# A change to a kernel

A Trainium2 kernel in raw Bass. Each change is traced through the code before it is run; then its result is given, and at the end why.

## The inputs

From the reference program:

~~~python
kernel_name = 'mk_xattn_ffn_d1_seqx_r8_ed7b4d'
~~~

The reference program's inputs, by name, type and shape:

~~~text
x: float32 [2, 512, 128]
ctx_1024: float32 [2, 32, 128]
L0_xattn_Wq: float32 [128, 128]
L0_xattn_bq: float32 [128]
L0_xattn_Wk: float32 [128, 128]
L0_xattn_bk: float32 [128]
L0_xattn_Wv: float32 [128, 128]
L0_xattn_bv: float32 [128]
L0_xattn_Wo: float32 [128, 128]
L0_xattn_bo: float32 [128]
L0_ffn_gate_weight: float32 [32, 128]
L0_ffn_e_score_correction_bias: float32 [32]
L0_ffn_experts_gate_up: float32 [32, 128, 128]
L0_ffn_experts_down: float32 [32, 128, 64]
L0_ffn_shared_gate_w: float32 [128, 128]
L0_ffn_shared_up_w: float32 [128, 128]
L0_ffn_shared_down_w: float32 [128, 128]
~~~

## The kernel

This version passes the check below. Parts that the changes do not touch are left out, as marked.

~~~python
from contextlib import ExitStack
import concourse.bass as bass
from concourse import mybir
F32 = mybir.dt.float32
F32R = mybir.dt.float32r
BF16 = mybir.dt.bfloat16
ALU = mybir.AluOpType
ACT = mybir.ActivationFunctionType
AXIS_X = mybir.AxisListType.X
P = 128
B = 2
SEQ = 512
TPB = SEQ // P
T = B * SEQ
HEADS, HD, KEYS = 16, 8, 32
HPG = P // KEYS
HG = HEADS // HPG
VE_W = HPG * HD + HPG
EXPERTS, GROUPS, TOP_GROUPS, TOP_K = 32, 8, 4, 6
EPG = EXPERTS // GROUPS
ROUTE_SCALE = 2.5
INTER = 64
PAIRS = EXPERTS // 2
# ... lines 24 to 40 stand in the diff
TAKEN = 3.0e38
SMALL = [("ctx4T", B * P), ("wk", P), ("wq", P), ("bq", 1), ("bk", 1),
         ("wv", P), ("wo", P), ("bv", P), ("bo", P), ("gate", EXPERTS), ("ebias", EXPERTS)]
def columns(names):
    at, where = 0, {}
# ... lines 46 to 50 left out
SMALL_CUTS = [0, SMALL_AT["wv"][0], SMALL_W]
def xattn_moe(nc, x_tok, small_in, weights_in, route_rows, out_t):
    ctx = ExitStack()
    with ctx:
        def sb(name, shape, dt=F32):
            return ctx.enter_context(nc.sbuf_tensor(name, shape, dt))
        def sem(name):
            return ctx.enter_context(nc.semaphore(name))
        routes = sb("routes", [P, SLOTS * SEQ])
        x, xn, xb, att, y = (routes[:, n * T:(n + 1) * T] for n in range(5))
        probs = routes[:, 5 * T:(5 + HG) * T].rearrange("p (b g s) -> p b g s", b=B, g=HG)
        small = sb("small", [P, SMALL_W])
        raw_w = sb("raw_w", [P, (PAIRS + 1) * W_PAIR])
        def part(name):
            return small[:, SMALL_AT[name][0]:SMALL_AT[name][1]]
# ... lines 66 to 79 stand in the diff
        kblk_lo = sb("kblk_lo", [P, B, HEADS, KEYS], F32R)
        v_rep = sb("v_rep", [P, B, P])
        v_ext = sb("v_ext", [P, B, HG, VE_W])
        wq_hi = sb("wq_hi", [P, P], F32R)
        wq_lo = sb("wq_lo", [P, P], F32R)
        stats = sb("stats", [P, B * TPB, 6])
        mv = sb("mv", [P, B * TPB, 2])
        std = sb("std", [P, B * TPB])
        rstd = sb("rstd", [P, B * TPB])
        xn_hi = sb("xn_hi", [P, T], F32R)
        xn_lo = sb("xn_lo", [P, T], F32R)
# ... lines 91 to 95 left out
        att_t = sb("att_t", [P, T])
        stats2 = sb("stats2", [P, B * TPB, 6])
        mv2 = sb("mv2", [P, B * TPB, 2])
        rstd2 = sb("rstd2", [P, B * TPB])
        minus_half = sb("minus_half", [P, TPB])
        var_eps = sb("var_eps", [P, B * TPB])
        yn = sb("yn", [P, T])
        yn_hi = sb("yn_hi", [P, T], F32R)
        yn_lo = sb("yn_lo", [P, T], F32R)
# ... lines 105 to 116 left out
        e_mark = sb("e_mark", [P, B, TPB, e_pad])
        chosen = sb("chosen", [P, B, TPB, EXPERTS])
        ch_sum = sb("ch_sum", [P, B, TPB])
# ... lines 120 to 128 stand in the diff
        w_hi = [sb(f"w_hi{p}", [P, split_width(p)], F32R) for p in range(PAIRS + 1)]
        w_lo = [sb(f"w_lo{p}", [P, split_width(p)], F32R) for p in range(PAIRS + 1)]
        nmr = sb("nmr", [P, B * TPB])
        nmr2 = sb("nmr2", [P, B * TPB])
        act_g = [sb(f"act_g{j}", [P, SEQ]) for j in range(2)]
        h = [sb(f"h{j}", [P, SEQ]) for j in range(H_BUFS)]
# ... lines 135 to 140 stand in the diff
            return raw_w[:, ring_at(n):ring_at(n) + SEQ]
        def split_under(n):
            return (ring_at(n) + SEQ - 1) // W_PAIR + 1
        bank = [ctx.enter_context(nc.psum_tensor(f"bank{i}", [P, SEQ], F32)) for i in range(8)]
        k_ps, v_ps = bank[6], bank[5]
        xn_bank = [bank[0], bank[3]]
# ... lines 147 to 150 left out
        att_bank = [[bank[0], bank[4]], [bank[1], bank[1]]]
        proj_bank = [[bank[0], bank[4]], [bank[5], bank[5]]]
        yn_bank = [[bank[0], bank[4]], [bank[1], bank[1]]]
        router_bank = [bank[7], bank[5]]
# ... lines 155 to 157 left out
        spread_bank = bank[7]
        def per_batch(name):
            return [sem(f"{name}_b{b}") for b in range(B)]
        x_in = per_batch("x_in")
        small_in_s = [sem(f"small_in{n}") for n in range(2)]
        w_in = [sem(f"w_in{n}") for n in range(len(W_CUTS) - 1)]
# ... lines 164 to 169 left out
        ident_set = sem("ident_set")
# ... lines 171 to 174 left out
        pick_set = sem("pick_set")
# ... lines 176 to 180 left out
        rstd2_ready = per_batch("rstd2_ready")
# ... lines 182 to 184 left out
        table = sem("table")
        std_ready = per_batch("std_ready")
        k_hi_ready = sem("k_hi_ready")
        xn_act_ready = per_batch("xn_act_ready")
        xn_hi_ready = per_batch("xn_hi_ready")
        q_hi_ready = per_batch("q_hi_ready")
# ... lines 191 to 201 stand in the diff
        h_hi_ready = sem("h_hi_ready")
        result_ready = [sem(f"result_ready{n}") for n in range(3)]
        vec_step = sem("vec_step")
        var_ready = per_batch("var_ready")
        nmr_ready = per_batch("nmr_ready")
        xn_dve_ready = sem("xn_dve_ready")
        kv_read = sem("kv_read")
        small_hi_ready = sem("small_hi_ready")
        xn_lo_ready = per_batch("xn_lo_ready")
        q_lo_ready = per_batch("q_lo_ready")
        smax_ready = per_batch("smax_ready")
        att_ready = per_batch("att_ready")
        y_ready = per_batch("y_ready")
        var2_ready = per_batch("var2_ready")
# ... lines 216 to 222 stand in the diff
        kv_done = sem("kv_done")
        xn_t_done = per_batch("xn_t_done")
# ... lines 225 to 229 left out
        att_t_done = per_batch("att_t_done")
        proj_done = per_batch("proj_done")
# ... lines 232 to 238 stand in the diff
        spread_done = sem("spread_done")
        down_done = sem("down_done")
        def unit(n):
            return (0, n) if n <= PAIRS else (1, (n - PAIRS) % (PAIRS + 1))
# ... lines 243 to 252 left out
        def tile_of(tensor, b, t, w=P):
            i = b * TPB + t
            return tensor[:, i * w:(i + 1) * w]
        def row(tensor, b):
            return tensor[:, b * SEQ:(b + 1) * SEQ]
        def stretch(tensor, b, lo, hi):
            return tensor[:, b * SEQ + lo * P:b * SEQ + hi * P]
# ... lines 260 to 279 left out
            def rows(b):
                sp.wait_ge(comb_rows_ready[b], 1)
                sp.dma_start(row(route_rows, b), row(comb_rows, b)).then_inc(rows_out[b], 16)
                sp.wait_ge(rows_out[b], 16)
# ... lines 284 to 303 left out
        def _(pool):
            steps = [0]
            def step(ins):
                steps[0] += 1
                ins.then_inc(pool_step, 1)
                pool.wait_ge(pool_step, steps[0])
# ... lines 310 to 317 left out
            nc.gpsimd.affine_select(out=head_of_row[:], in_=head_of_row[:], compare_op=ALU.is_ge, fill=0.0,
                                    base=HD - 1, pattern=[[HD, HEADS]], channel_multiplier=-1).then_inc(heads_set, 1)
            step(nc.gpsimd.memset(local_head[:], 1.0))
            step(nc.gpsimd.affine_select(out=local_head[:], in_=local_head[:], compare_op=ALU.is_ge, fill=0.0,
                                         base=0, pattern=[[-KEYS, HPG], [0, HD]], channel_multiplier=1))
            step(nc.gpsimd.affine_select(out=local_head[:], in_=local_head[:], compare_op=ALU.is_ge, fill=0.0,
                                         base=KEYS - 1, pattern=[[KEYS, HPG], [0, HD]], channel_multiplier=-1))
            step(nc.gpsimd.memset(neg_pick[:], -1.0))
            nc.gpsimd.affine_select(out=neg_pick_r[:].rearrange("p g (h k) -> p g h k", h=HPG),
                                    in_=neg_pick[:].rearrange("p g (h k) -> p g h k", h=HPG),
                                    compare_op=ALU.is_equal, fill=0.0, base=0,
                                    pattern=[[-HPG, HG], [-1, HPG], [0, KEYS]],
                                    channel_multiplier=1).then_inc(neg_pick_set, 1)
# ... lines 331 to 335 left out
            def keys_low(b):
                pool.wait_ge(kv_read, 1)
                nc.gpsimd.tensor_tensor(kblk_lo[:, b], keys_of(k_lo, b), head_mask(),
                                        ALU.mult).then_inc(kblk_lo_ready[b], 1)
            def values(b):
                pool.wait_ge(kv_read, 2)
                mask = local_head[:].rearrange("p h d -> p (h d)").unsqueeze(1).broadcast_to([P, HG, HPG * HD])
                nc.gpsimd.tensor_tensor(v_ext[:, b, :, 0:HPG * HD],
                                        v_rep[:, b].rearrange("p (g c) -> p g c", g=HG), mask,
                                        ALU.mult).then_inc(vext_ready[b], 1)
# ... lines 346 to 348 left out
            def with_bias(b):
                pool.wait_ge(small_in_s[1], 16)
                pool.wait_ge(x_in[b], 16)
                nc.gpsimd.tensor_tensor(row(xb, b).rearrange("p (t f) -> p t f", t=TPB),
                                        row(x, b).rearrange("p (t f) -> p t f", t=TPB),
                                        part("bo").unsqueeze(1).broadcast_to([P, TPB, P]),
# ... lines 355 to 361 stand in the diff
                v = slice(b * TPB + lo, b * TPB + hi)
                pool.wait_ge(var2_ready[b], count)
                nc.gpsimd.tensor_tensor(rstd2[:, v], var_eps[:, v], minus_half[:, lo:hi],
                                        ALU.pow).then_inc(rstd2_ready[b], 1)
            def gated(n):
                pool.wait_ge(silu_ready, n + 1)
                pool.wait_ge(up_read, n)
                nc.gpsimd.tensor_tensor(gu(n), gu(n), act_g[n % 2][:], ALU.mult).then_inc(gu_pool_ready, 1)
            def low_part(n):
                i = split_index(n)
                pool.wait_ge(h_hi_ready, i + 1)
                nc.gpsimd.tensor_tensor(h_lo[i % 2], product_of(n), h_hi[i % 2].bitcast(F32),
                                        ALU.subtract).then_inc(h_lo_ready, 1)
            pool.wait_ge(heads_set, 1)
            pool.wait_ge(k_hi_ready, 1)
            pool.wait_ge(xn_dve_ready, 2)
# ... lines 378 to 382 left out
            with_bias(0)
            values(1)
# ... lines 385 to 415 stand in the diff
        @block.scalar
        def _(act):
            tables = [0]
            def load_table(func):
                if tables[0]:
                    act.wait_ge(table, tables[0])
                tables[0] += 1
                nc.scalar.activation(act_scratch[:], eps_col[:], func).then_inc(table, 1)
            def deviation(b):
                v = slice(b * TPB, (b + 1) * TPB)
                act.wait_ge(var_ready[b], 1)
                nc.scalar.activation(std[:, v], mv[:, v, 1], ACT.Sqrt, bias=eps_col[:]).then_inc(std_ready[b], 1)
# ... lines 428 to 433 left out
            def normalise_again(b, tiles, count):
                act.wait_ge(nmr2_ready[b], count)
                for t in tiles:
                    i = b * TPB + t
                    nc.scalar.activation(tile_of(yn, b, t), tile_of(y, b, t), ACT.Identity, bias=nmr2[:, i:i + 1],
                                         scale=rstd2[:, i:i + 1]).then_inc(yn_ready[b], 1)
            def evacuate(dst, src, wait, n, ready):
                act.wait_ge(wait, n)
                nc.scalar.activation(dst, src, ACT.Copy).then_inc(ready, 1)
# ... lines 443 to 446 left out
            def exps(b, g):
                act.wait_ge(score_t_done[b], g + 1)
                nc.scalar.activation(probs[:, b, g], shift_bank[b][g][:], ACT.Exp,
                                     scale=HD ** -0.5).then_inc(probs_ready[b], 1)
            def sigmoid(b):
                act.wait_ge(logits_done[b], 1)
                nc.scalar.activation(row(score_t, b), router_bank[b][0:EXPERTS, :],
# ... lines 454 to 461 stand in the diff
            def silu(n):
                act.wait_ge(gate_done, n + 1)
                if n >= 2:
                    act.wait_ge(*gated_at(n - 2))
                nc.scalar.activation(act_g[n % 2][:], gate_bank[n % 2][:], ACT.Silu).then_inc(silu_ready, 1)
            def up_out(n):
                act.wait_ge(up_done, n + 1)
                act.wait_ge(w_lo_ready, split_under(n))
                nc.scalar.activation(gu(n), up_bank[n % 2][:], ACT.Copy).then_inc(up_read, 1)
            def high_part(n):
                i = split_index(n)
                if routed(n):
                    act.wait_ge(h_ready, n)
                else:
                    act.wait_ge(*gated_at(n))
                if i >= 2:
                    act.wait_ge(down_done, n - 1 if n - 2 not in RAW_DOWN else n - 2)
                nc.scalar.activation(h_hi[i % 2], product_of(n), ACT.Copy).then_inc(h_hi_ready, 1)
            def rows(b):
                evacuate(row(comb_rows, b), router_bank[b][0:EXPERTS, :], comb_rows_done[b], 1, comb_rows_ready[b])
# ... lines 482 to 487 left out
            evacuate(row(xn_hi, 0), xn_bank[0][:], xn_t_done[0], 1, xn_hi_ready[0])
            deviation(1)
            query(0)
# ... lines 491 to 526 stand in the diff
            silu(3)
            up_out(3)
            high_weights(15)
# ... lines 530 to 559 stand in the diff
            for half in range(2):
                nc.scalar.activation(stretch(result, 1, 2 * half, 2 * half + 2),
# ... lines 562 to 564 left out
            act.dma_start(stretch(out_t, 1, 2, 4), stretch(result, 1, 2, 4)).then_inc(out_done, 16)
        @block.vector
        def _(dve):
# ... lines 568 to 573 left out
            def step(ins):
                mark(ins)
                settle()
            def moments(src, st, out, b, lo=0, hi=TPB):
                for t in range(lo, hi):
                    mark(nc.vector.bn_stats(st[:, b * TPB + t], tile_of(src, b, t)))
                settle()
                for t in range(lo, hi):
                    last = nc.vector.bn_aggr(out[:, b * TPB + t], st[:, b * TPB + t])
                return last
            def reciprocal_deviation(b):
# ... lines 585 to 587 left out
                nc.vector.scalar_tensor_tensor(nmr[:, v], mv[:, v, 0], -1.0, rstd[:, v], ALU.mult,
                                               ALU.mult).then_inc(nmr_ready[b], 1)
            def normalise(b, tiles):
                for t in tiles:
                    i = b * TPB + t
                    nc.vector.tensor_scalar(tile_of(xn, b, t), tile_of(x, b, t), mv[:, i, 0:1], rstd[:, i:i + 1],
                                            ALU.subtract, ALU.mult).then_inc(xn_dve_ready, 1)
            def low_of(lo, hi, src, hi_ready, count, ready):
                dve.wait_ge(hi_ready, count)
                nc.vector.tensor_tensor(lo, src, hi.bitcast(F32), ALU.subtract).then_inc(ready, 1)
            def query_low(b):
# ... lines 599 to 604 stand in the diff
                    dve.wait_ge(smax_set, 1)
                nc.vector.tensor_reduce(out=smax[:, b * TPB + t, 0:HEADS],
                                        in_=bank[6 + t % 2][:].rearrange("p (h k) -> p h k", k=KEYS),
                                        op=ALU.max, axis=AXIS_X).then_inc(smax_ready[b], 1)
            def attended(b, half):
# ... lines 610 to 615 left out
                nc.vector.tensor_tensor(
                    att[:, i * P:(i + 2) * P].rearrange("p (g h d) -> p g h d", h=HPG, d=HD),
                    sums[:, :, 0:HPG * HD].rearrange("p g (h d) -> p g h d", d=HD),
                    dens.unsqueeze(3).broadcast_to([P, 2 * HG, HPG, HD]), ALU.mult).then_inc(att_ready[b], 1)
            def residual(b, lo, hi, count):
                dve.wait_ge(proj_done[b], count)
                dve.wait_ge(xb_ready[b], 1)
                nc.vector.tensor_tensor(stretch(y, b, lo, hi), proj_bank[b][lo // 2][:, lo * P:hi * P],
                                        stretch(xb, b, lo, hi), ALU.add).then_inc(y_ready[b], 1)
                dve.wait_ge(y_ready[b], count)
                mark(moments(y, stats2, mv2, b, lo, hi))
                settle()
                v = slice(b * TPB + lo, b * TPB + hi)
                nc.vector.tensor_scalar(var_eps[:, v], mv2[:, v, 1], EPS, 0.0, ALU.add,
                                        ALU.add).then_inc(var2_ready[b], 1)
            def shift_again(b, lo, hi, count):
                v = slice(b * TPB + lo, b * TPB + hi)
# ... lines 633 to 638 stand in the diff
                                             part("ebias").unsqueeze(1).broadcast_to([P, TPB, EXPERTS]), ALU.add))
                step(nc.vector.tensor_reduce(out=g_max[:, b, :, 0:GROUPS],
# ... lines 641 to 663 left out
            def route_weights(b):
                settle()
                step(nc.vector.scalar_tensor_tensor(chosen[:, b], e_mark[:, b, :, 0:EXPERTS], TAKEN, router_scores(b),
                                                    ALU.is_equal, ALU.mult))
                step(nc.vector.tensor_reduce(out=ch_sum[:, b], in_=chosen[:, b], op=ALU.add, axis=AXIS_X))
                step(nc.vector.tensor_scalar(ch_sc[:, b], ch_sum[:, b], 1e-20, 1.0 / ROUTE_SCALE, ALU.add, ALU.mult))
                step(nc.vector.reciprocal(ch_rec[:, b], ch_sc[:, b]))
# ... lines 671 to 683 stand in the diff
                if n < RING:
                    dve.wait_ge(w_lo_ready, split_under(n))
                elif n == RING:
                    dve.wait_ge(h_lo_ready, 1)
                else:
                    dve.wait_ge(h_ready, n - RING)
                nc.vector.tensor_tensor(gu(n), up_bank[n % 2][:], act_g[n % 2][:], ALU.mult).then_inc(gu_ready, 1)
            def weighted(n):
                b, pair = unit(n)
# ... lines 693 to 701 left out
                elif b == 0:
                    dve.wait_ge(near_routes_in[pair - NEAR - 1], 2 * 16)
                    route = slot(NEAR_SLOTS[pair - NEAR - 1])
                else:
                    dve.wait_ge(far_routes_in[pair - 1], 2 * 16)
                    route = slot(FAR_SLOTS[pair - 1])
                nc.vector.tensor_tensor(h[n % H_BUFS][:], route, gu(n), ALU.mult).then_inc(h_ready, 1)
            dve.wait_ge(x_in[0], 16)
            moments(x, stats, mv, 0).then_inc(var_ready[0], 1)
# ... lines 711 to 713 left out
            normalise(0, (0, 1))
            dve.wait_ge(k_hi_ready, 1)
# ... lines 716 to 773 stand in the diff
            dve.wait_ge(h_ready, UNITS - 1 - RING)
            for half in range(2):
                cols = slice(half * 2 * P, (half + 1) * 2 * P)
                nc.vector.tensor_tensor(gu(UNITS - 1)[:, cols], up_bank[(UNITS - 1) % 2][:, cols],
                                        act_g[(UNITS - 1) % 2][:, cols], ALU.mult).then_inc(last_gu_ready, 1)
        @block.tensor
        def _(pe):
# ... lines 781 to 785 left out
            def turn(where, src, b, lo, hi):
                for t in range(lo, hi):
                    last = nc.tensor.transpose(where[:, t * P:(t + 1) * P], tile_of(src, b, t), ident[:])
                return last
# ... lines 790 to 793 left out
            def query_low(b):
                pe.wait_ge(xn_lo_ready[b], 1)
                low(q_bank[b][:], (wq_hi[:], wq_lo[:]), (row(xn_hi, b), row(xn_lo, b))).then_inc(q_done[b], 1)
            def scores(b, t):
# ... lines 798 to 808 left out
            def turn_max(b, t):
                if t == 0:
                    pe.wait_ge(*((xn_lo_ready[0], 1) if b == 0 else (q_lo_ready[1], 1)))
                pe.wait_ge(smax_ready[b], t + 1)
                last = nc.tensor.transpose(smax_bank[b][:, t * P:(t + 1) * P], smax[:, b * TPB + t], ident[:])
                if t == TPB - 1:
                    last.then_inc(smax_t_done[b], 1)
# ... lines 816 to 833 left out
            def shifted_low(b, g):
                if g == 0:
                    pe.wait_ge(q_lo_ready[b], 1)
                low(shift_bank[b][g][:], keys_for(b, g), (row(q_hi, b), row(q_lo, b)), stop=False)
            def shift(b, g):
                if g == 0:
                    pe.wait_ge(neg_pick_set, 1)
                    pe.wait_ge(smax_t_ready[b], 1)
                nc.tensor.matmul(shift_bank[b][g][:], neg_pick_r[:, g], row(smax_t, b),
                                 start=False, stop=True).then_inc(score_t_done[b], 1)
# ... lines 844 to 856 left out
            def turn_att(b, lo, hi):
                pe.wait_ge(att_ready[b], hi // 2)
                turn(att_bank[b][lo // 2], att, b, lo, hi).then_inc(att_t_done[b], 1)
            def project(b, lo, hi, count):
                pe.wait_ge(att_t_ready[b], count)
                if b == 1:
                    pe.wait_ge(att_ready[1], 2)
                for t in range(lo, hi):
                    last = nc.tensor.matmul(proj_bank[b][lo // 2][:, t * P:(t + 1) * P], tile_of(att_t, b, t), part("wo"),
                                            start=True, stop=True)
                last.then_inc(proj_done[b], 1)
            def turn_yn(b, lo, hi):
                pe.wait_ge(yn_ready[b], hi)
                turn(yn_bank[b][lo // 2], yn, b, lo, hi).then_inc(yn_t_done[b], 1)
            def logits(b):
                pe.wait_ge(small_hi_ready, 2)
                pe.wait_ge(yn_hi_ready[b], 2 - b)
# ... lines 874 to 879 left out
                pe.wait_ge(yn_lo_ready[b], 2 - b)
                low(out, lhs_t, rhs).then_inc(logits_done[b], 1)
            def turn_scores(b):
                pe.wait_ge(sigmoid_ready[b], 1)
                for t in range(TPB):
                    last = nc.tensor.transpose(router_scores(b)[:, t], tile_of(score_t, b, t), ident[0:EXPERTS, 0:EXPERTS])
                last.then_inc(score_back[b], 1)
            def turn_rows(b):
                pe.wait_ge(comb_ready[b], 1)
# ... lines 889 to 903 stand in the diff
                for t in range(TPB):
                    nc.tensor.matmul(acc[b][:, t * P:(t + 1) * P], tile_of(y, b, t), ident[:],
                                     is_transpose=True, start=t == 0, stop=False)
            def weights_of(pair, cols):
                return (w_hi[pair][:, cols], w_lo[pair][:, cols])
            def gate(n):
                b, pair = unit(n)
                if n == 0:
                    pe.wait_ge(yn_hi_ready[0], 2)
                    pe.wait_ge(probs_ready[1], 2)
                elif n == 1:
                    pe.wait_ge(yn_lo_ready[0], 2)
                else:
                    pe.wait_ge(silu_ready, n - 1)
                if n == PAIRS + 1:
                    pe.wait_ge(yn_lo_ready[1], 1)
# ... lines 920 to 926 left out
            def up(n):
                b, pair = unit(n)
# ... lines 929 to 939 left out
            def gate_up(n):
                gate(n)
                up(n)
# ... lines 943 to 952 stand in the diff
                if n in RAW_DOWN:
                    pe.wait_ge(h_ready, n)
                    nc.tensor.matmul(acc[b][:], raw_w[:, pair * W_PAIR + W_GU:(pair + 1) * W_PAIR], h[n % H_BUFS][:],
                                     start=False, stop=n == PAIRS).then_inc(down_done, 1)
# ... lines 957 to 963 left out
            def keep_warm(where, n):
                for _ in range(n):
                    nc.tensor.matmul(where[:], warm[:, 0:P], warm[:], start=True, stop=True)
            pe.wait_ge(warm_set, 1)
            keep_warm(bank[7], WARM)
            pe.wait_ge(small_in_s[0], 16)
# ... lines 970 to 987 stand in the diff
            keep_warm(bank[4], 3)
            scores(0, 0)
# ... lines 990 to 1040 stand in the diff
            shift(1, 3)
            head_sums(1, 0, 0)
            head_sums(1, 1, 0)
            turn_yn(0, 0, 2)
# ... lines 1045 to 1094 stand in the diff
                pe.wait_ge(last_gu_ready, half + 1)
                nc.tensor.matmul(acc[1][:, cols], raw_w[:, W_GU:W_PAIR], gu(UNITS - 1)[:, cols],
                                 start=False, stop=half == 1).then_inc(down_done, 1)
def kernel(**inputs):
# ... lines 1099 to 1114 left out
    down = a["ffn_experts_down"].transpose(0, 2, 1).reshape(PAIRS, P, P).transpose(1, 0, 2)
# ... lines 1116 to 1131 left out
~~~

## The check

Each version is built for the chip and then run in the instruction-level simulator with its race detector on. The run must end, and the outputs must be finite and agree with the reference within bounds. A version can fail by a data race, a semaphore race, a deadlock, NaN or inf, wrong values, a read of memory that it has not written, or a refusal by the build. The simulator fills memory that was never written with NaN and refuses most reads of bytes that still belong to an earlier tile. The race detector takes semaphore waits and drains, with what follows from them, as order. Queue order serves between TensorE's matmuls and transposes, except in the row-tile case below; on another engine it does not order a compute instruction's write after an earlier compute instruction's read, whatever the distance. It also counts as data races, when nothing orders them, two engines on one PSUM bank and 32-partition quadrant, reads included; two matmuls from different row tiles of one tiling mode into one bank and quadrant; and two Pool instructions in which different Q7 cores both read or both write the same 16 partitions, the cores being counted from each operand's start partition. A wait on an engine's compute instruction covers its earlier compute instructions. Most reads of SBUF or PSUM bytes last written under another tensor's name are refused, padding included.

## Change 1, to the kernel above

~~~diff
--- before.py
+++ after.py
@@ -24,17 +24,30 @@
 W_GU, W_D = 2 * P, P
 W_PAIR = W_GU + W_D
 UNITS = B * (PAIRS + 1)
-K = 6
+K = 8
 NEAR = 5
 FAR = PAIRS - NEAR
 RING = K + 2
 H_BUFS = 3
+DVE_HIGH = (1, 2, 3, 4, 5)
 RAW_DOWN = (PAIRS, UNITS - B, UNITS - 1)
-DOWN_AFTER = {n: (n - 2,) for n in range(15, UNITS)}
-DOWN_AFTER.update({7: (1,), 8: (2, 3), 9: (4,), 10: (5, 6), 11: (7,), 12: (8, 9), 13: (10,), 14: (11, 12)})
+CATCH_UP = (21, 24, 26, 28, 31)
+def downs_after():
+    table, m = {}, 1
+    for n in range(K + 1, UNITS + 2):
+        count = 2 if n in CATCH_UP else 1
+        table[n] = tuple(range(m, m + count))
+        m += count
+    return table
+DOWN_AFTER = downs_after()
+ALL_DONE = [n for n, ms in DOWN_AFTER.items() if PAIRS in ms][0]
+def weighted_at(n):
+    if n <= K + NEAR:
+        return DOWN_AFTER[n + 1] + (DOWN_AFTER[n + 2] if n == K + NEAR else ())
+    return DOWN_AFTER[n + 2]
 WARM = 9
 SLOTS = 18
-PARTS = 3
+PARTS = 2
 W_CUTS = [0, 3, 6, 11, PAIRS + 1]
 EPS = 1e-5
 SENTINEL = -3.0e38
@@ -66,14 +79,13 @@
         eps_col = sb("eps_col", [P, 1])
         act_scratch = sb("act_scratch", [P, 1])
         warm = sb("warm", [P, SEQ], BF16)
-        pool_scratch = sb("pool_scratch", [P, 1])
         ident = sb("ident", [P, P])
-        ident_bf = sb("ident_bf", [P, P], BF16)
         head_of_row = sb("head_of_row", [P, HEADS])
         local_head = sb("local_head", [P, HPG, HD])
         neg_pick = sb("neg_pick", [P, HG, P])
         neg_pick_r = sb("neg_pick_r", [P, HG, P], F32R)
-        pick = sb("pick", [PARTS * EXPERTS, (K + 1) * P], BF16)
+        pick = sb("pick", [PARTS * EXPERTS, NEAR * P])
+        pick_r = sb("pick_r", [PARTS * EXPERTS, NEAR * P], F32R)
         k_hi = sb("k_hi", [P, B * KEYS], F32R)
         k_lo = sb("k_lo", [P, B * KEYS])
         kblk_hi = sb("kblk_hi", [P, B, HEADS, KEYS], F32R)
@@ -120,9 +132,7 @@
         ch_sc = sb("ch_sc", [P, B, TPB])
         ch_rec = sb("ch_rec", [P, B, TPB])
         comb = sb("comb", [P, B, TPB, EXPERTS])
-        comb_r1 = sb("comb_r1", [P, B, TPB, EXPERTS])
-        comb3 = sb("comb3", [P, B, TPB, PARTS, EXPERTS], BF16)
-        comb_t = sb("comb_t", [PARTS * EXPERTS, T], BF16)
+        comb_t = sb("comb_t", [PARTS * EXPERTS, SEQ], F32R)
         comb_rows = sb("comb_rows", [EXPERTS, T])
         def split_width(p):
             return W_GU if p == PAIRS else W_PAIR
@@ -135,6 +145,10 @@
         h_hi = [q_hi[:, j * SEQ:(j + 1) * SEQ] for j in range(2)]
         h_lo = [q_lo[:, j * SEQ:(j + 1) * SEQ] for j in range(2)]
         result = att_t
+        def high_weight_at(pair):
+            if pair in DVE_HIGH:
+                return w_hi_dve_ready, DVE_HIGH.index(pair) + 1
+            return w_hi_ready, pair + 1 - len([p for p in DVE_HIGH if p < pair])
         def ring_at(n):
             return W_PAIR + n % RING * SEQ
         def gu(n):
@@ -191,11 +205,12 @@
         smax_t_ready = per_batch("smax_t_ready")
         probs_ready = per_batch("probs_ready")
         w_hi_ready = sem("w_hi_ready")
+        w_hi_dve_ready = sem("w_hi_dve_ready")
         att_t_ready = per_batch("att_t_ready")
         yn_ready = per_batch("yn_ready")
         yn_hi_ready = per_batch("yn_hi_ready")
         sigmoid_ready = per_batch("sigmoid_ready")
-        comb_t_ready = sem("comb_t_ready")
+        comb_hi_ready = sem("comb_hi_ready")
         comb_rows_ready = per_batch("comb_rows_ready")
         silu_ready = sem("silu_ready")
         up_read = sem("up_read")
@@ -216,7 +231,7 @@
         nmr2_ready = per_batch("nmr2_ready")
         yn_lo_ready = per_batch("yn_lo_ready")
         comb_ready = per_batch("comb_ready")
-        comb3_ready = sem("comb3_ready")
+        comb_lo_ready = sem("comb_lo_ready")
         gu_ready = sem("gu_ready")
         h_ready = sem("h_ready")
         last_gu_ready = sem("last_gu_ready")
@@ -232,7 +247,6 @@
         yn_t_done = per_batch("yn_t_done")
         logits_done = per_batch("logits_done")
         score_back = per_batch("score_back")
-        comb_t_done = sem("comb_t_done")
         comb_rows_done = per_batch("comb_rows_done")
         gate_done = sem("gate_done")
         up_done = sem("up_done")
@@ -355,7 +369,7 @@
                                         ALU.add).then_inc(xb_ready[b], 1)
             def low_weights(pair):
                 n = split_width(pair)
-                pool.wait_ge(w_hi_ready, pair + 1)
+                pool.wait_ge(*high_weight_at(pair))
                 nc.gpsimd.tensor_tensor(w_lo[pair][:], raw_w[:, pair * W_PAIR:pair * W_PAIR + n],
                                         w_hi[pair][:].bitcast(F32), ALU.subtract).then_inc(w_lo_ready, 1)
             def deviation(b, lo, hi, count):
@@ -385,31 +399,30 @@
             with_bias(1)
             nc.gpsimd.memset(g_max[:], SENTINEL).then_inc(pads_set, 1)
             nc.gpsimd.memset(masked[:], SENTINEL).then_inc(pads_set, 1)
-            pool.wait_ge(ident_set, 1)
-            nc.gpsimd.tensor_copy(ident_bf[:], ident[:]).then_inc(ident_set, 1)
-            step(nc.gpsimd.memset(pick[:], 0.0))
-            for k in range(PARTS):
-                step(nc.gpsimd.affine_select(out=pick[:], in_=pick[:], compare_op=ALU.not_equal, fill=1.0,
-                                             base=-k * EXPERTS, pattern=[[-2, K + 1], [-1, 2], [0, INTER]],
-                                             channel_multiplier=1))
-            nc.gpsimd.memset(pool_scratch[:], 0.0).then_inc(pick_set, 1)
-            for pair in range(8):
+            for pair in range(10):
                 low_weights(pair)
             deviation(0, 0, 2, 1)
             deviation(0, 2, 4, 2)
-            for pair in range(8, 14):
+            for pair in range(10, 13):
                 low_weights(pair)
+            step(nc.gpsimd.memset(pick[:], 0.0))
+            step(nc.gpsimd.affine_select(out=pick[:], in_=pick[:], compare_op=ALU.not_equal, fill=1.0, base=0,
+                                         pattern=[[-2, NEAR], [-1, 2], [0, INTER]], channel_multiplier=1))
+            nc.gpsimd.affine_select(out=pick_r[:], in_=pick[:], compare_op=ALU.not_equal, fill=1.0, base=-EXPERTS,
+                                    pattern=[[-2, NEAR], [-1, 2], [0, INTER]],
+                                    channel_multiplier=1).then_inc(pick_set, 1)
+            low_part(0)
             gated(1)
-            low_part(0)
+            low_weights(13)
+            gated(2)
             low_weights(14)
-            gated(2)
+            gated(3)
             low_weights(15)
-            gated(3)
+            gated(4)
             low_weights(16)
-            gated(4)
+            for n in range(5, K + 1):
+                gated(n)
             deviation(1, 0, 4, 1)
-            gated(5)
-            gated(6)
             for n in range(1, UNITS):
                 if n not in RAW_DOWN:
                     low_part(n)
@@ -454,8 +467,8 @@
                                      ACT.Sigmoid).then_inc(sigmoid_ready[b], 1)
             def high_weights(*pairs):
                 for pair in pairs:
-                    if pair in W_CUTS:
-                        act.wait_ge(w_in[W_CUTS.index(pair)], 16)
+                    if pair in W_CUTS or pair == DVE_HIGH[-1] + 1:
+                        act.wait_ge(w_in[[lo <= pair for lo in W_CUTS].index(False) - 1], 16)
                     at = pair * W_PAIR
                     nc.scalar.activation(w_hi[pair][:], raw_w[:, at:at + split_width(pair)],
                                          ACT.Copy).then_inc(w_hi_ready, 1)
@@ -491,36 +504,32 @@
             normalise(1, range(TPB))
             load_table(ACT.Exp)
             evacuate(row(xn_hi, 1), xn_bank[1][:], xn_t_done[1], 1, xn_hi_ready[1])
-            high_weights(0, 1)
+            high_weights(0)
             evacuate(row(smax_t, 0), smax_bank[0][:], smax_t_done[0], 1, smax_t_ready[0])
-            exps(0, 0)
+            for g in range(HG):
+                exps(0, g)
             query(1)
-            exps(0, 1)
-            exps(0, 2)
-            exps(0, 3)
-            high_weights(2, 3, 4, 5, 6)
+            high_weights(6, 7, 8)
             evacuate(stretch(att_t, 0, 0, 2), att_bank[0][0][:, 0:2 * P], att_t_done[0], 1, att_t_ready[0])
-            high_weights(7)
+            high_weights(9)
+            evacuate(stretch(att_t, 0, 2, 4), att_bank[0][1][:, 2 * P:4 * P], att_t_done[0], 2, att_t_ready[0])
             evacuate(row(smax_t, 1), smax_bank[1][:], smax_t_done[1], 1, smax_t_ready[1])
-            evacuate(stretch(att_t, 0, 2, 4), att_bank[0][1][:, 2 * P:4 * P], att_t_done[0], 2, att_t_ready[0])
+            high_weights(10)
             for g in range(HG):
                 exps(1, g)
-            normalise_again(0, (0, 1), 1)
             evacuate(stretch(yn_hi, 0, 0, 2), yn_bank[0][0][:, 0:2 * P], yn_t_done[0], 1, yn_hi_ready[0])
-            normalise_again(0, (2, 3), 2)
+            normalise_again(0, (2, 3), 1)
             evacuate(stretch(yn_hi, 0, 2, 4), yn_bank[0][1][:, 2 * P:4 * P], yn_t_done[0], 2, yn_hi_ready[0])
             load_table(ACT.Sigmoid)
-            high_weights(8, 9)
+            high_weights(11)
             sigmoid(0)
             load_table(ACT.Silu)
-            high_weights(10)
+            high_weights(12)
             silu(0)
-            high_weights(11)
             silu(1)
             high_part(0)
             up_out(1)
-            high_weights(12, 13)
-            evacuate(row(att_t, 1), att_bank[1][0][:], att_t_done[1], 1, att_t_ready[1])
+            high_weights(13)
             silu(2)
             up_out(2)
             high_weights(14)
@@ -530,30 +539,34 @@
             silu(4)
             up_out(4)
             high_weights(16)
-            rows(0)
-            normalise_again(1, range(TPB), 1)
+            evacuate(row(att_t, 1), att_bank[1][0][:], att_t_done[1], 1, att_t_ready[1])
             silu(5)
-            evacuate(comb_t[:, 0:SEQ], router_bank[0][:].bitcast(BF16)[0:PARTS * EXPERTS, 0:SEQ],
-                     comb_t_done, 1, comb_t_ready)
             up_out(5)
-            evacuate(row(yn_hi, 1), yn_bank[1][0][:], yn_t_done[1], 1, yn_hi_ready[1])
             silu(6)
             up_out(6)
+            silu(7)
+            up_out(7)
+            evacuate(comb_t[0:EXPERTS, :], router_bank[0][0:EXPERTS, :], comb_rows_done[0], 1, comb_hi_ready)
+            silu(8)
+            up_out(8)
+            act.wait_ge(comb_lo_ready, 1)
+            rows(0)
             high_part(1)
+            normalise_again(1, range(TPB), 1)
             for n in range(K + 1, UNITS):
-                first, *second = [m for m in DOWN_AFTER.get(n + 1, ()) if m not in RAW_DOWN] or [None]
-                if first is not None:
-                    high_part(first)
-                if n == K + 2:
+                if n == 11:
+                    evacuate(row(yn_hi, 1), yn_bank[1][0][:], yn_t_done[1], 1, yn_hi_ready[1])
+                if n == 14:
                     load_table(ACT.Sigmoid)
                     sigmoid(1)
                     load_table(ACT.Silu)
                 silu(n)
-                for m in second:
-                    high_part(m)
-                if n == 13:
+                for m in DOWN_AFTER[n + 1]:
+                    if m not in RAW_DOWN:
+                        high_part(m)
+                if n == 19:
                     rows(1)
-                if n == PAIRS + 3:
+                if n == ALL_DONE + 2:
                     act.wait_ge(down_done, PAIRS + 1)
                     nc.scalar.activation(row(result, 0), acc[0][:], ACT.Copy).then_inc(result_ready[0], 1)
             act.wait_ge(down_done, UNITS + 1)
@@ -599,6 +612,12 @@
                 dve.wait_ge(q_hi_ready[b], 1)
                 nc.vector.scalar_tensor_tensor(row(q_lo, b), q_bank[b][:], part("bq"), row(q_hi, b).bitcast(F32),
                                                ALU.add, ALU.subtract).then_inc(q_lo_ready[b], 1)
+            def high_weights(*pairs):
+                for pair in pairs:
+                    if pair in W_CUTS or pair == DVE_HIGH[0]:
+                        dve.wait_ge(w_in[[lo <= pair for lo in W_CUTS].index(False) - 1], 16)
+                    at = pair * W_PAIR
+                    nc.vector.tensor_copy(w_hi[pair][:], raw_w[:, at:at + split_width(pair)]).then_inc(w_hi_dve_ready, 1)
             def score_max(b, t):
                 dve.wait_ge(score_done[b], t + 1)
                 if b == 0 and t == 0:
@@ -633,6 +652,12 @@
                 dve.wait_ge(rstd2_ready[b], count)
                 nc.vector.scalar_tensor_tensor(nmr2[:, v], mv2[:, v, 0], -1.0, rstd2[:, v], ALU.mult,
                                                ALU.mult).then_inc(nmr2_ready[b], 1)
+            def normalise_again(b, tiles, count):
+                dve.wait_ge(rstd2_ready[b], count)
+                for t in tiles:
+                    i = b * TPB + t
+                    nc.vector.tensor_scalar(tile_of(yn, b, t), tile_of(y, b, t), mv2[:, i, 0:1], rstd2[:, i:i + 1],
+                                            ALU.subtract, ALU.mult).then_inc(yn_ready[b], 1)
             def route_groups(b):
                 dve.wait_ge(score_back[b], 1)
                 step(nc.vector.tensor_tensor(sfc[:, b], router_scores(b),
@@ -671,13 +696,10 @@
                 nc.vector.tensor_tensor(comb[:, b], chosen[:, b],
                                         ch_rec[:, b].unsqueeze(2).broadcast_to([P, TPB, EXPERTS]),
                                         ALU.mult).then_inc(comb_ready[b], 1)
-            def route_parts():
-                dve.wait_ge(comb_ready[0], 1)
-                step(nc.vector.tensor_copy(comb3[:, 0, :, 0], comb[:, 0]))
-                step(nc.vector.tensor_tensor(comb_r1[:, 0], comb[:, 0], comb3[:, 0, :, 0], ALU.subtract))
-                step(nc.vector.tensor_copy(comb3[:, 0, :, 1], comb_r1[:, 0]))
-                nc.vector.tensor_tensor(comb3[:, 0, :, 2], comb_r1[:, 0], comb3[:, 0, :, 1],
-                                        ALU.subtract).then_inc(comb3_ready, 1)
+            def route_low():
+                dve.wait_ge(comb_hi_ready, 1)
+                nc.vector.tensor_tensor(comb_t[EXPERTS:2 * EXPERTS, :], router_bank[0][0:EXPERTS, :],
+                                        comb_t[0:EXPERTS, :].bitcast(F32), ALU.subtract).then_inc(comb_lo_ready, 1)
             def gated(n):
                 dve.wait_ge(silu_ready, n + 1)
                 dve.wait_ge(up_done, n + 1)
@@ -716,58 +738,59 @@
             nc.vector.scalar_tensor_tensor(k_lo[:], k_ps[:, 0:B * KEYS], part("bk"), k_hi[:].bitcast(F32),
                                            ALU.add, ALU.subtract).then_inc(kv_read, 1)
             nc.vector.tensor_tensor(wq_lo[:], part("wq"), wq_hi[:].bitcast(F32), ALU.subtract).then_inc(small_hi_ready, 1)
+            dve.wait_ge(x_in[1], 16)
+            moments(x, stats, mv, 1).then_inc(var_ready[1], 1)
+            low_of(row(xn_lo, 0), row(xn_hi, 0), xn_bank[0][:], xn_hi_ready[0], 1, xn_lo_ready[0])
             dve.wait_ge(kv_done, 2)
             dve.wait_ge(small_in_s[1], 16)
             nc.vector.tensor_tensor(v_rep[:], v_ps[:, 0:B * P].rearrange("p (b f) -> p b f", b=B),
                                     part("bv").unsqueeze(1).broadcast_to([P, B, P]), ALU.add).then_inc(kv_read, 1)
-            dve.wait_ge(x_in[1], 16)
-            moments(x, stats, mv, 1).then_inc(var_ready[1], 1)
-            low_of(row(xn_lo, 0), row(xn_hi, 0), xn_bank[0][:], xn_hi_ready[0], 1, xn_lo_ready[0])
             reciprocal_deviation(1)
-            query_low(0)
             for t in range(TPB):
                 score_max(0, t)
+            query_low(0)
             low_of(row(xn_lo, 1), row(xn_hi, 1), xn_bank[1][:], xn_hi_ready[1], 1, xn_lo_ready[1])
             step(nc.vector.tensor_copy(gate_hi[:], part("gate")))
             nc.vector.tensor_tensor(gate_lo[:], part("gate"), gate_hi[:].bitcast(F32),
                                     ALU.subtract).then_inc(small_hi_ready, 1)
+            high_weights(*DVE_HIGH)
             query_low(1)
-            score_max(1, 0)
-            score_max(1, 1)
-            score_max(1, 2)
+            for t in range(3):
+                score_max(1, t)
             attended(0, 0)
             score_max(1, 3)
             attended(0, 1)
             residual(0, 0, 2, 1)
             residual(0, 2, 4, 2)
-            shift_again(0, 0, 2, 1)
+            normalise_again(0, (0, 1), 1)
             shift_again(0, 2, 4, 2)
             low_of(stretch(yn_lo, 0, 0, 2), stretch(yn_hi, 0, 0, 2), yn_bank[0][0][:, 0:2 * P], yn_hi_ready[0], 1,
                    yn_lo_ready[0])
             low_of(stretch(yn_lo, 0, 2, 4), stretch(yn_hi, 0, 2, 4), yn_bank[0][1][:, 2 * P:4 * P], yn_hi_ready[0], 2,
                    yn_lo_ready[0])
-            attended(1, 0)
-            attended(1, 1)
             gated(0)
             dve.wait_ge(pads_set, 2)
             route_groups(0)
-            residual(1, 0, 4, 1)
             route_experts(0)
             route_weights(0)
-            route_parts()
+            attended(1, 0)
+            attended(1, 1)
+            route_low()
+            residual(1, 0, 4, 1)
+            weighted(1)
             shift_again(1, 0, 4, 1)
-            low_of(row(yn_lo, 1), row(yn_hi, 1), yn_bank[1][0][:], yn_hi_ready[1], 1, yn_lo_ready[1])
-            weighted(1)
             for n in range(K + 1, UNITS):
-                for m in DOWN_AFTER.get(n + 1, (UNITS - B,)):
+                if n == 11:
+                    low_of(row(yn_lo, 1), row(yn_hi, 1), yn_bank[1][0][:], yn_hi_ready[1], 1, yn_lo_ready[1])
+                for m in weighted_at(n):
                     weighted(m)
                 if n < UNITS - 1:
                     gated(n)
-                if n == 9:
+                if n == 15:
                     route_groups(1)
-                if n == 10:
+                if n == 16:
                     route_experts(1)
-                if n == 11:
+                if n == 17:
                     route_weights(1)
             dve.wait_ge(silu_ready, UNITS)
             dve.wait_ge(up_done, UNITS)
@@ -889,15 +912,6 @@
                 for t in range(TPB):
                     last = nc.tensor.transpose(router_bank[b][0:EXPERTS, t * P:(t + 1) * P], comb[:, b, t], ident[:])
                 last.then_inc(comb_rows_done[b], 1)
-            def turn_parts():
-                pe.wait_ge(comb3_ready, 1)
-                pe.wait_ge(ident_set, 2)
-                pe.wait_ge(comb_rows_ready[0], 1)
-                for t in range(TPB):
-                    last = nc.tensor.transpose(
-                        router_bank[0][:].bitcast(BF16)[0:PARTS * EXPERTS, t * P:(t + 1) * P],
-                        comb3[:, 0, t].rearrange("p k e -> p (k e)"), ident_bf[:])
-                last.then_inc(comb_t_done, 1)
             def inject(b):
                 pe.wait_ge(y_ready[b], 2 - b)
                 pe.wait_ge(yn_lo_ready[b], 2 - b)
@@ -943,10 +957,11 @@
             def spread(n):
                 if n == 1:
                     pe.wait_ge(pick_set, 1)
-                    pe.wait_ge(comb_t_ready, 1)
+                    pe.wait_ge(comb_rows_ready[0], 1)
+                    pe.wait_ge(comb_lo_ready, 1)
                 else:
                     pe.wait_ge(h_ready, n - 1)
-                nc.tensor.matmul(spread_bank[:], pick[:, (n - 1) * P:n * P], comb_t[:, 0:SEQ],
+                nc.tensor.matmul(spread_bank[:], pick_r[:, (n - 1) * P:n * P], comb_t[:],
                                  start=True, stop=True).then_inc(spread_done, 1)
             def down(n):
                 b, pair = unit(n)
@@ -970,18 +985,16 @@
             ctx_t = part("ctx4T").rearrange("p (b r k) -> p b r k", b=B, r=HPG)
             nc.tensor.matmul(k_ps[:, 0:B * KEYS], part("wk"), ctx_t[:, :, 0, :],
                              start=True, stop=True).then_inc(kv_done, 1)
+            pe.wait_ge(ident_set, 1)
+            pe.wait_ge(xn_dve_ready, 2)
+            turn(xn_bank[0], xn, 0, 0, 2)
+            pe.wait_ge(xn_act_ready[0], 2)
+            turn(xn_bank[0], xn, 0, 2, 4).then_inc(xn_t_done[0], 1)
             pe.wait_ge(small_in_s[1], 16)
             for b in range(B):
                 last = nc.tensor.matmul(v_ps[:, b * P:(b + 1) * P], part("ctx4T")[:, b * P:(b + 1) * P],
                                         part("wv"), start=True, stop=True)
             last.then_inc(kv_done, 1)
-            keep_warm(bank[7], 2)
-            pe.wait_ge(ident_set, 1)
-            pe.wait_ge(xn_dve_ready, 2)
-            turn(xn_bank[0], xn, 0, 0, 2)
-            pe.wait_ge(xn_act_ready[0], 2)
-            turn(xn_bank[0], xn, 0, 2, 4).then_inc(xn_t_done[0], 1)
-            keep_warm(bank[4], 3)
             query_high(0)
             keep_warm(bank[4], 1)
             query_low(0)
@@ -990,51 +1003,50 @@
             scores(0, 1)
             shifted_high(0, 0)
             scores(0, 2)
+            shifted_high(0, 1)
+            scores(0, 3)
             pe.wait_ge(xn_act_ready[1], TPB)
             turn(xn_bank[1], xn, 1, 0, 4).then_inc(xn_t_done[1], 1)
-            shifted_high(0, 1)
-            scores(0, 3)
-            shifted_high(0, 2)
-            for g in range(3):
-                shifted_low(0, g)
             for t in range(TPB):
                 turn_max(0, t)
             query_high(1)
+            shifted_low(0, 0)
+            shifted_low(0, 1)
             shift(0, 0)
+            shift(0, 1)
+            shifted_high(0, 2)
+            shifted_low(0, 2)
+            shift(0, 2)
             query_low(1)
-            shift(0, 1)
-            shift(0, 2)
             head_sums(0, 0, 0)
-            head_sums(0, 1, 0)
-            scores(1, 0)
             shifted_high(0, 3)
             shifted_low(0, 3)
-            scores(1, 1)
             shift(0, 3)
             head_sums(0, 0, 1)
             head_sums(0, 0, 2)
+            scores(1, 0)
+            scores(1, 1)
+            head_sums(0, 0, 3)
+            head_sums(0, 1, 0)
             scores(1, 2)
-            head_sums(0, 0, 3)
             head_sums(0, 1, 1)
+            head_sums(0, 1, 2)
             scores(1, 3)
-            head_sums(0, 1, 2)
             head_sums(0, 1, 3)
+            turn_att(0, 0, 2)
             shifted_high(1, 0)
             shifted_low(1, 0)
-            turn_max(1, 0)
-            turn_max(1, 1)
-            turn_att(0, 0, 2)
-            turn_max(1, 2)
-            turn_max(1, 3)
+            project(0, 0, 2, 1)
+            turn_att(0, 2, 4)
+            for t in range(TPB):
+                turn_max(1, t)
+            project(0, 2, 4, 2)
             shifted_high(1, 1)
             shifted_low(1, 1)
-            turn_att(0, 2, 4)
             shift(1, 0)
-            project(0, 0, 2, 1)
+            shift(1, 1)
             shifted_high(1, 2)
             shifted_low(1, 2)
-            shift(1, 1)
-            project(0, 2, 4, 2)
             shift(1, 2)
             shifted_high(1, 3)
             shifted_low(1, 3)
@@ -1045,50 +1057,43 @@
             head_sums(1, 0, 1)
             head_sums(1, 1, 1)
             turn_yn(0, 2, 4)
-            head_sums(1, 0, 2)
-            head_sums(1, 1, 2)
             logits(0)
             gate_up(0)
-            head_sums(1, 0, 3)
-            head_sums(1, 1, 3)
             inject(0)
             gate_up(1)
             turn_scores(0)
+            gate_up(2)
+            head_sums(1, 0, 2)
+            head_sums(1, 1, 2)
+            gate_up(3)
+            head_sums(1, 0, 3)
+            head_sums(1, 1, 3)
+            down(0)
+            gate_up(4)
+            gate_up(5)
             turn_att(1, 0, 4)
-            gate(2)
-            down(0)
+            gate_up(6)
             project(1, 0, 4, 1)
-            up(2)
-            gate_up(3)
-            gate_up(4)
+            gate_up(7)
             turn_rows(0)
-            gate_up(5)
-            turn_parts()
-            gate(6)
-            turn_yn(1, 0, 4)
-            up(6)
-            spread(1)
-            logits(1)
-            inject(1)
-            gate(7)
-            spread(2)
-            up(7)
-            spread(3)
-            down(1)
-            gate(8)
-            spread(4)
-            up(8)
-            spread(5)
-            down(2)
-            down(3)
-            for n in range(9, UNITS):
+            gate_up(8)
+            for n in range(K + 1, UNITS):
+                if n <= K + NEAR:
+                    spread(n - K)
                 if n == 10:
+                    turn_yn(1, 0, 4)
+                if n == 12:
+                    logits(1)
+                if n == 13:
+                    inject(1)
+                if n == 15:
                     turn_scores(1)
-                if n == 13:
+                if n == 19:
                     turn_rows(1)
                 gate_up(n)
                 for m in DOWN_AFTER[n]:
                     down(m)
+            down(UNITS - B - 1)
             down(UNITS - B)
             for half in range(2):
                 cols = slice(half * 2 * P, (half + 1) * 2 * P)
~~~

### Trace

1. Hunks in order.
- Constants: K=8, RING=10, DVE_HIGH, `downs_after`, `weighted_at`, PARTS=2.
- Buffers: `pick` becomes F32 with an F32R copy `pick_r`. `comb_t` becomes [64,512] F32R. `comb3`, `comb_r1`, `ident_bf` and `pool_scratch` go.
- Semaphores: `w_hi_dve_ready`, `comb_hi_ready` and `comb_lo_ready` are added. `comb_t_done` and `comb3_ready` go.
- Pool: picks are built later, and `gated(1..8)` run there.
- Act: it splits pairs 0 and 6..16 only, does `comb_hi` and `rows(0)`, and has a new loop.
- DVE: it splits pairs 1..5, does `normalise_again(0,(0,1))` and `route_low`, and has a new order.
- PE: new order, with `turn_parts` and some warm matmuls gone.

2. Table. UNITS=34. `DOWN_AFTER`: 9:(1) … 20:(12), 21:(13,14), 22:(15), 23:(16), 24:(17,18), 25:(19), 26:(20,21), 27:(22), 28:(23,24), 29:(25), 30:(26), 31:(27,28), 32:(29), 33:(30), 34:(31), 35:(32). Thus ALL_DONE=23. PE adds `down(31)` and `down(32)` after the loop, and then two halves, so `down_done` ends at 35=UNITS+1. `weighted_at`: 9→2, 12→5, 13→6,7, 14→8, 33→32. Each of 1..32 comes once, in order.

3. Is the ring overrun? `ring_at(9)+512`=5504, below 6528. `split_under(9)`=15, covering pairs 13 and 14. `split_under(8)`=13, which Pool's low 12 meets before `gated(1)`. Unit 10 reuses unit 0's slot after `h_lo_ready` 1. Unit 11 waits for `h_ready` 1 and unit 33 for 23. Pair 16's raw down columns start at 6400 and pair 0's end at 384, both outside the ring.

4. Split weights. `high_weight_at(0)`=1, pair 6 gives 2, pair 16 gives 12. Act's order 0,6,7,…,16 matches. Input waits: pair 1 on DVE uses `w_in[0]`, pair 3 `w_in[1]`, pair 6 on Act `w_in[2]`, pair 11 `w_in[3]`. Low parts wait for the right counter, so a `w_lo_ready` wait covers both. The weight wait inside `gate` is in left-out lines.

5. Spread operands. `pick` holds ones at p=2k+j, and `pick_r` adds p=32+2k+j; `step` waits separate the three Pool operations. `pick_set` is incremented by the last write itself. Matmul operands are both F32R with 64 rows, and high plus low restores the weight. `comb_t[32:64]` is written from partitions 0..31, starting on a quadrant. Its inputs are one PSUM and one SBUF, within the Trainium skill's PSUM page limit of one PSUM tensor input for VectorE.

6. Bank 7 around `turn_rows(0)`. Could Act and DVE read it together? Act copies high after `comb_rows_done`; DVE waits for `comb_hi_ready`; Act does `act.wait_ge(comb_lo_ready, 1)` before `rows(0)`. `spread(1)` waits for `comb_rows_ready[0]` and `comb_lo_ready`. Every access is chained.

7. Both DVE and Act increment `yn_ready[0]`: can PE's wait for 2 be met by the wrong ones? Act first waits for `yn_t_done[0]` 1 in its evacuation, which follows PE's wait for 2. Only then does it add tiles 2 and 3. Its `nmr2_ready[0]` count is 1, and only one increment remains for batch 0.

8. Deadlock, middle phase. Act's att_t evacuation before `silu(5)` needs `turn_att(1)`, which PE issues after `gate_up(5)`; that needs `silu_ready` 4. DVE reaches `attended(1)` after routes(0), and head sums end after `gate_up(3)`. Act's comb evacuation follows `up_out(7)`; PE has `turn_rows(0)` after `gate_up(7)`. DVE `route_low` follows. `residual(1)` needs `project(1)`, already issued. Pool `gated(8)` needs `up_out(8)`, ahead of Act's `comb_lo_ready` wait. Pool then does deviation(1), DVE shift_again, Act normalise_again. Nothing closes a cycle.

9. Loop trips. n=9: spread(1) releases `weighted(1)`, and `down(1)` uses `high_part(1)`. DVE `weighted(2)` waits for spread(2) in PE trip 10, ahead of `turn_yn(1)`, which needs only shift_again(1), already issued. n=12: `weighted(5)` waits for PE trip 13's spread(5); PE needs gated(10) and high_part(4), both earlier. n=13: `weighted(7)` reuses `h[1]` of unit 4, released by low_part(4). n=22: `weighted(18)` needs low_part(15), which follows high_part(15) in Act trip 21. n=33: `weighted(32)` needs low_part(29), which follows high_part(29) in Act trip 31. Batch 1: scores at 15, route weights at DVE 17, `turn_rows(1)` at 19, first batch 1 route at 22. All advance.

10. Early PSUM. DVE's v read now follows `low_of` of xn_lo(0), so `xn_lo_ready[0]` no longer covers bank 5. `scores(0,2)` follows smax increments, which cover it, so `shifted_high(0,1)` is safe from that read whichever bank it uses if the left-out score wait holds. `shifted_high(0,0)` would be exposed to that read only if its bank is 5; `shift_bank` is left out.

11. `query_low(0)` on DVE now follows all score maxima, and PE's `query_high(1)` precedes `shifted_low(0,0)`, which waits for `q_lo_ready[0]`. Shared query banks would race. `q_bank` and the body of `query_high` are left out. `shifted_high(0,2)` moves behind that same wait, which fits `q_bank[0]` being shared with that shift bank instead. This stays open, without a printed conflict.

12. `residual(1)` reads `xb` after `route_low`, so `rows(0)` no longer implies that read. A near route landing in xb row 1 would race; `NEAR_SLOTS` and the sync waits are left out.

13. Space: pick +3328, `ident_bf` −256, `comb_r1` −1024, `comb3` −1536, scratch −4, giving +508 bytes with `comb_t` unchanged at 2048. The total cannot be formed.

14. Weighing. The printed counts, ring, handoffs and waits all close. The riskiest printed access is the three-way read of bank 7, closed by `act.wait_ge(comb_lo_ready, 1)`. The leftover danger is a race over an unseen bank or slot assignment (steps 10 to 12). The forecast is a pass, with a data race as the main alternative.

Verdict before the run: it passes the check (chance of passing: 67 in 100).

### Result

The version passed the check.

## Why change 1 passed

A near version deadlocked:

~~~text
DeadlockException: Deadlock detected!
simulate(): machine quiescent with 21 timeline(s) still parked — deadlock:
  core 0 I-1487: parked on SemWait { wait: SyncWait { sync_type: semaphore, id: 216, ant_name: Some("yn_lo_ready_b1"), wait_mode: sem_ge_imm, wait_value: Some(1), wait_reg: None }, receive_overhead_ns: 29 }
  core 0 I-267: parked on SemWait { wait: SyncWait { sync_type: semaphore, id: 189, ant_name: Some("h_hi_ready"), wait_mode: sem_ge_imm, wait_value: Some(6), wait_reg: None }, receive_overhead_ns: 35 }
[cut]
~~~

From that version to this one:

~~~diff
--- before.py
+++ after.py
@@ -555,5 +555,5 @@
             normalise_again(1, range(TPB), 1)
             for n in range(K + 1, UNITS):
-                if n == 12:
+                if n == 11:
                     evacuate(row(yn_hi, 1), yn_bank[1][0][:], yn_t_done[1], 1, yn_hi_ready[1])
                 if n == 14:
@@ -781,8 +781,8 @@
             shift_again(1, 0, 4, 1)
             for n in range(K + 1, UNITS):
+                if n == 11:
+                    low_of(row(yn_lo, 1), row(yn_hi, 1), yn_bank[1][0][:], yn_hi_ready[1], 1, yn_lo_ready[1])
                 for m in weighted_at(n):
                     weighted(m)
-                if n == 12:
-                    low_of(row(yn_lo, 1), row(yn_hi, 1), yn_bank[1][0][:], yn_hi_ready[1], 1, yn_lo_ready[1])
                 if n < UNITS - 1:
                     gated(n)
@@ -1081,5 +1081,5 @@
                 if n <= K + NEAR:
                     spread(n - K)
-                if n == 11:
+                if n == 10:
                     turn_yn(1, 0, 4)
                 if n == 12:
~~~

The tightest place is batch 1's `yn_lo` between the spreads. In trip 12 PE issues `spread(4)`, then `logits(1)`, which has `pe.wait_ge(yn_lo_ready[b], 2 - b)`. DVE trip 12 runs `weighted(5)`, since `weighted_at(12)` is (5), and that needs `spread(5)` from PE trip 13.

In the near version DVE ran `weighted(5)` first and the batch 1 `low_of` after it. PE could not pass `logits(1)` to reach `spread(5)`, and DVE could not reach `low_of`. The message shows `yn_lo_ready_b1` parked at 1. The `h_hi_ready` wait for 6 is likely Pool's `low_part(5)`, starved because `high_part(5)` needs `weighted(5)`.

Here `if n == 11:` puts `low_of` ahead of `weighted(4)`. Its input comes from Act's evacuation before `silu(11)`, fed by `turn_yn(1, 0, 4)` in PE trip 10. The DVE work before it ends with trip 10: `weighted(3)` needs `spread(3)`, at the head of PE trip 11. None of this needs `logits(1)`, so the cycle is gone. The rule comes from the code: each engine's program stops at its own wait, so the increment must not stand behind work that the waiter issues later.

On a chip. No chip run of this version is shown, and a pass in the simulator leaves that open.

The trace in hindsight. The outcome was right, but step 9 cleared the deciding trip without the wait that matters. Its "PE needs gated(10) and high_part(4), both earlier" leaves out `logits(1)`, which stands between `spread(4)` and `spread(5)` and waits for `yn_lo_ready[1]`. The same omission would have cleared the near version.

Step 9 is false in "`turn_yn(1)`, which needs only shift_again(1)": it waits for `yn_ready[1]` to reach 4, given by Act's four tiles in `normalise_again(1, range(TPB), 1)`.

Steps 10, 11 and 12 rested on left-out banks, query code and slots. The pass shows no race there under the checker. The tables in steps 2 to 4 and the +508 bytes in step 13 recount correctly.

To carry over. When a software-pipelined loop is re-timed across engines, list every wait the producer engine passes before the awaited instruction, one-off blocks such as `logits(1)` included, and check that each one's increment does not sit behind the consumer's own wait.
